# A change to a kernel

A Trainium2 kernel in Tile for eight cores. Each change is traced through the code before it is run; then its result is given, and at the end why.

## The inputs

From the reference program:

~~~python
kernel_name = 'mk_prb_d1_jaxref_r4_4adf6a'
~~~

The reference program's inputs, by name, type and shape, before any split over the cores:

~~~text
L0_attn_x: bfloat16 [1, 2048, 512]
L0_attn_x_q: bfloat16 [1, 1, 512]
L0_attn_x_k: bfloat16 [1, 1, 512]
L0_attn_x_v: bfloat16 [1, 1, 512]
L0_attn_Wq: bfloat16 [512, 512]
L0_attn_Wk: bfloat16 [512, 512]
L0_attn_Wv: bfloat16 [512, 512]
L0_attn_emb0: bfloat16 [1, 1, 512]
L0_attn_emb1: bfloat16 [1, 1, 512]
L0_ffn_Wr: bfloat16 [64, 512]
L0_ffn_router_bias: bfloat16 [64]
L0_ffn_affinity: bfloat16 [64, 4]
L0_ffn_te_W1: bfloat16 [256, 512]
L0_ffn_te_b1: bfloat16 [256]
L0_ffn_te_W2: bfloat16 [4, 256]
L0_ffn_te_b2: bfloat16 [4]
L0_ffn_Wg: bfloat16 [64, 512, 128]
L0_ffn_Wu: bfloat16 [64, 512, 128]
L0_ffn_Wd: bfloat16 [64, 128, 512]
L0_ffn_Sg: bfloat16 [2, 512, 512]
L0_ffn_Su: bfloat16 [2, 512, 512]
L0_ffn_Sd: bfloat16 [2, 512, 512]
~~~

## The kernel

This version passes the check below. Parts that the changes do not touch are left out, as marked.

~~~python
import numpy as np
import ml_dtypes
import concourse.bass as bass
from concourse import mybir
from concourse.kernels.custom_comms.mesh import (
    tile_mesh_allgather_device,
    tile_mesh_alltoall_device,
)
BF = mybir.dt.bfloat16
F32 = mybir.dt.float32
I32 = mybir.dt.int32
U32 = mybir.dt.uint32
ALU = mybir.AluOpType
ACTF = mybir.ActivationFunctionType
AX = mybir.AxisListType
ALL = [list(range(8))]
NT = 20
NTS = 16
CAP = 288
NX = NT - 8
T = 2048
TH = 0.001
def input_shard_spec():
    return {"L0_attn_x": (None, ("core_a", "core_b", "hbm"), None)}
def kernel(tc, ins, outs):
# ... lines 26 to 31 left out
    rows = lambda a: np.tile(np.asarray(a, dtype=np.float64)[None, :], (128, 1))
    neg = np.where(p_[None, :] >= p_[:, None], 0.0, -30000.0)
# ... lines 34 to 45 left out
    def build(parts, dt):
        off, o = {}, 0
        for n, a in parts:
            off[n] = (o, a.shape[1])
            o += a.shape[1]
        return off, np.concatenate([a for _, a in parts], 1).astype(dt)
# ... lines 52 to 57 left out
    xn_own_d = nc.dram_tensor("xn_own_d", [256, 512], BF)
    ret_d = nc.dram_tensor("ret_d", [8 * CAP, 512], BF)
    xn_all_d = ret_d[0:T, :]
    rcv_d = nc.dram_tensor("rcv_d", [8 * CAP + 128, 512], BF)
    from contextlib import ExitStack
    with ExitStack() as st:
        cst = st.enter_context(tc.tile_pool(name="cst", bufs=1))
        wk = st.enter_context(tc.tile_pool(name="wk", bufs=2))
        ps = st.enter_context(tc.tile_pool(name="ps", bufs=1, space=bass.MemoryType.PSUM))
        def ps1(tag, shape, dt=F32):
            return ps.tile(list(shape), dt, tag=tag, bufs=2 if tag in "Sg" else 1, name="ps" + tag)
        def psS(shape=(128, 512), dt=F32):
            return ps1("S", shape, dt)
        turn = [0]
        def psR(shape=(128, 512), dt=F32):
            turn[0] += 1
            return ps1("Sg"[turn[0] % 2], shape, dt)
        ET = mybir.EngineType
        with tc.manual_schedule():
            def after(dma, ev):
                tc.add_manual_dep(getattr(dma, "ins", dma), getattr(ev, "ins", ev).name, mybir.DependencyInfo(mybir.DependencyClass.Sync, mybir.DependencyReason.DATA), reason="keep the DMA rings short")
            cbt = cst.tile(list(cb.shape), BF, name="cbt")
            cft = cst.tile(list(cf.shape), F32, name="cft")
            B = lambda n: cbt[:, offb[n][0]:offb[n][0] + offb[n][1]]
            C = lambda n: cft[:, offf[n][0]:offf[n][0] + offf[n][1]]
            xo = cst.tile([128, 2, 512], BF, name="xo")
            Wr_n = cst.tile([64, 512], BF, name="Wr_n")
            te1_n = cst.tile([128, 2, 512], BF, name="te1_n")
            te2_n = cst.tile([4, 256], BF, name="te2_n")
            aff = cst.tile([128, 64, 4], BF, name="aff")
            b1 = cst.tile([128, 2], BF, name="b1")
            b2 = cst.tile([128, 4], BF, name="b2")
            rb = cst.tile([128, 64], BF, name="rb")
            bef = cst.tile([1, 1024], BF, name="bef")
            ownm = cst.tile([128, 16], F32, name="ownm")
            mix = cst.tile([128, 3, 4], BF, name="mix")
            wn = {c: cst.tile([128, 4, 512], BF, name="wn" + c) for c in "qkv"}
            def load_wn(c):
                return nc.sync.dma_start(out=wn[c][:], in_=ins["L0_attn_W" + c][:, :].rearrange("(o p) d -> p o d", p=128))
# ... lines 97 to 108 left out
            kbt = cst.tile([65, T], BF, name="kbt")
            qb = cst.tile([65, T], BF, name="qb")
            va = cst.tile([128, 16, 65], BF, name="va")
            zero = cst.tile([128, 512], BF, name="zero")
# ... lines 113 to 117 left out
            warm = cst.tile([1, 2], F32, name="warm")
            nc.gpsimd.memset(warm[:], 0.0)
            nc.scalar.activation(warm[:, 0:1], warm[:, 0:1], ACTF.Gelu)
            bs = cst.tile([128, 2, 6], F32, name="bs")
            mv = cst.tile([128, 2, 2], F32, name="mv")
# ... lines 123 to 126 left out
            rs = cst.tile([128, 2], F32, name="rs")
            ve = cst.tile([128, 2], F32, name="ve")
            nc.vector.tensor_scalar(ve[:], mv[:, :, 1], 1e-5, None, op0=ALU.add)
            mh = cst.tile([128, 2], F32, name="mh")
            nc.gpsimd.memset(mh[:], -0.5)
            nc.gpsimd.tensor_tensor(rs[:], ve[:], mh[:], op=ALU.pow)
            xn = cst.tile([128, 2, 512], BF, name="xn")
            for i in range(2):
                nc.vector.tensor_scalar(xn[:, i, :], xo[:, i, :], mv[:, i, 0:1], rs[:, i:i + 1], op0=ALU.subtract, op1=ALU.mult)
            xT = cst.tile([128, 4, 256], BF, name="xT")
# ... lines 137 to 144 left out
            WrT = cst.tile([128, 4, 64], BF, name="WrT")
            nc.vector.tensor_copy(WrT[:], pw[:])
            te1T = cst.tile([128, 4, 256], BF, name="te1T")
# ... lines 148 to 155 left out
            te2T = cst.tile([128, 2, 4], F32, name="te2T")
# ... lines 157 to 163 left out
            xms = cst.tile([128, 8], F32, name="xms")
            ev_xms = nc.vector.tensor_copy(xms[:], pm[:])
            xma = cst.tile([128, 8, 8], F32, name="xma")
# ... lines 167 to 172 left out
            emb = cst.tile([128, 2, 512], BF, name="emb")
            embh = cst.tile([128, 2, 64], BF, name="embh")
# ... lines 175 to 179 left out
            WgS = cst.tile([128, 2, 8, 4, 128], BF, name="WgS")
            WdS = cst.tile([128, 8, 512], BF, name="WdS")
            Sgu = cst.tile([128, 2, 2, 4, 512], BF, name="Sgu", tag="big0")
            Sg, Su = Sgu[:, 0], Sgu[:, 1]
            Sd = cst.tile([128, 2, 4, 512], BF, name="Sd")
            def load_w(w, h):
                nmn = ("Wg", "Wu")[w]
                return nc.sync.dma_start(out=WgS[:, w, h * 4:h * 4 + 4].rearrange("p e k f -> p e (k f)"), in_=ins["L0_ffn_" + nmn][bass.ds(pid * 8 + h * 4, 4), :, :].rearrange("e (p k) f -> p e (k f)", k=4))
            def load_d(h):
                return nc.sync.dma_start(out=WdS[:, h * 4:h * 4 + 4], in_=ins["L0_ffn_Wd"][bass.ds(pid * 8 + h * 4, 4), :, :].rearrange("e f d -> f e d"))
            def load_s(tl, nmn, i):
                return nc.sync.dma_start(out=tl[:, i], in_=ins["L0_ffn_" + nmn][i].rearrange("(k p) d -> p k d", p=128))
            tile_mesh_allgather_device(tc, xn_all_d, xn_own_d[:, :], replica_groups=ALL)
            xnT = cst.tile([128, 4, 257], BF, name="xnT")
            pt2 = psR((128, 4, 256), BF)
            for k in range(4):
                for i in range(2):
                    nc.tensor.transpose(pt2[:, k, i * 128:(i + 1) * 128], xn[:, i, k * 128:(k + 1) * 128], identb)
            nc.scalar.copy(xnT[:, :, 1:257], pt2[:])
            mixf = cst.tile([128, 3, 4], F32, name="mixf")
            nc.vector.tensor_copy(mixf[:], mix[:])
            D = cst.tile([128, 4, 256], BF, name="D")
            inT = cst.tile([128, 3, 4, 256], BF, name="inT")
            def mixin(ci):
                for k in range(4):
                    nc.scalar.activation(inT[:, ci, k, :], D[:, k, :], ACTF.Copy, scale=mixf[:, ci, k:k + 1])
            def mixadd(ci):
                nc.vector.tensor_add(inT[:, ci, :, :], inT[:, ci, :, :], xnT[:, :, 1:257])
            wT = {c: cst.tile([128, 4, 512], BF, name=f"wT{c}") for c in "qkv"}
            def wtrans(c):
                for h in range(2):
                    ptw = psR((128, 2, 512), BF)
                    for k in range(2):
                        for o in range(4):
                            nc.tensor.transpose(ptw[:, k, o * 128:(o + 1) * 128], wn[c][:, o, (2 * h + k) * 128:(2 * h + k + 1) * 128], identb)
                    nc.scalar.copy(wT[c][:, 2 * h:2 * h + 2, :], ptw[:])
            pr = ps1("o", [128, 3, 64])
            for k in range(4):
                nc.tensor.matmul(pr[:, 2, :], B("ones"), WrT[:, k, :], start=(k == 0), stop=(k == 3))
# ... lines 219 to 221 left out
            cs = cst.tile([128, 64], F32, name="cs")
            nc.vector.tensor_copy(cs[:], pr[:, 2, :])
            Lraw = cst.tile([128, 2, 64], F32, name="Lraw")
            nm = cst.tile([128, 2], F32, name="nm")
            nc.vector.tensor_scalar(nm[:], mv[:, :, 0], -1.0, None, op0=ALU.mult)
            for i in range(2):
                tmp = wk.tile([128, 64], F32, name="tmpl")
                nc.vector.scalar_tensor_tensor(tmp[:], cs[:], nm[:, i:i + 1], pr[:, i, :], op0=ALU.mult, op1=ALU.add)
                nc.vector.tensor_scalar(Lraw[:, i, :], tmp[:], rs[:, i:i + 1], None, op0=ALU.mult)
            LBr = cst.tile([128, 2, 64], F32, name="LBr")
# ... lines 232 to 234 left out
            xmT = cst.tile([128, 4], F32, name="xmT")
            nc.vector.tensor_reduce(out=xmT[:], in_=xma[:, :, 0:4].rearrange("p r k -> p k r"), axis=AX.X, op=ALU.add)
            xmh = cst.tile([128, 2, 4], BF, name="xmh")
            nc.vector.tensor_copy(xmh[:, 0, :], xmT[:])
            nc.vector.tensor_sub(xmh[:, 1, :], xmT[:], xmh[:, 0, :])
            prv = cst.tile([128, 4, 8], F32, name="prv")
            nc.vector.tensor_tensor(prv[:], xma[:, :, 4:8].rearrange("p r k -> p k r"), ownm[:, 8:16].unsqueeze(1).to_broadcast([128, 4, 8]), op=ALU.mult)
            with nc.allow_low_precision("one nonzero term"):
                nc.vector.tensor_reduce(out=xnT[:, :, 0], in_=prv[:], axis=AX.X, op=ALU.add)
            nc.vector.tensor_sub(D[:], xnT[:, :, 0:256], xnT[:, :, 1:257])
            ph = ps1("t", [128, 2])
            for o in range(2):
                for k in range(4):
                    for w in range(2):
                        nc.tensor.matmul(ph[:, o:o + 1], te1T[:, k, o * 128:(o + 1) * 128], xmh[:, w, k:k + 1], start=(k == 0 and w == 0), stop=(k == 3 and w == 1))
            h1 = cst.tile([128, 2, 128], F32, name="h1")
            for o in range(2):
                nc.scalar.activation(h1[:, o, :], ph[:, o:o + 1].to_broadcast([128, 128]), ACTF.Gelu, bias=b1[:, o:o + 1], scale=1.0 / T)
            pz = ps1("t", [128, 4])
            for o in range(2):
                nc.tensor.matmul(pz[:], h1[:, o, :], te2T[:, o, :], start=(o == 0), stop=(o == 1))
            nc.scalar.activation(warm[:, 1:2], warm[:, 1:2], ACTF.Exp)
            z = cst.tile([128, 4], F32, name="z")
            ev_z = nc.vector.tensor_add(z[:], pz[:], b2[:])
            zm = cst.tile([128, 4], F32, name="zm")
            nc.vector.tensor_reduce(out=zm[:, 0:1], in_=z[:], axis=AX.X, op=ALU.max, negate=True)
            nc.scalar.activation(z[:], z[:], ACTF.Exp, bias=zm[:, 0:1], accum_out=zm[:, 1:2])
            mixin(0)
            mixin(1)
            nc.vector.reciprocal(zm[:, 2:3], zm[:, 1:2])
            nc.vector.tensor_scalar(z[:], z[:], zm[:, 2:3], 0.5, op0=ALU.mult, op1=ALU.mult)
            dom = cst.tile([128, 64], F32, name="dom")
# ... lines 267 to 269 left out
            qks = cst.tile([128, 8, 256], BF, name="qks")
            qks4 = qks[:].rearrange("p (m two) t -> p two m t", two=2)
            def qk(ci, c, hs=None):
                for h in (range(2) if hs is None else hs):
                    pq = psR((128, 2, 256))
                    for m in range(2):
                        for k in range(4):
                            nc.tensor.matmul(pq[:, m, :], wT[c][:, k, (2 * h + m) * 128:(2 * h + m + 1) * 128], inT[:, ci, k, :], start=(k == 0), stop=(k == 3))
                    for two in range(2):
                        nc.scalar.copy(qks4[ci * 64:(ci + 1) * 64, two, 2 * h:2 * h + 2], pq[two * 64:(two + 1) * 64])
            LB = cst.tile([128, 2, 64], F32, name="LB")
            nc.vector.tensor_tensor(LB[:], LBr[:], bc2(dom[:]), op=ALU.add)
            v8 = cst.tile([128, 2, 8], F32, name="v8")
            rep = cst.tile([128, 2, 64], F32, name="rep")
            for i in range(2):
                nc.vector.max(v8[:, i, :], LB[:, i, :])
            nc.vector.memset(v8[:, :, 4:8], 3.0e38)
            for i in range(2):
                nc.vector.match_replace(out=rep[:, i, :], in_to_replace=v8[:, i, :], in_values=LB[:, i, :], imm_value=-3.0e38)
            M = cst.tile([128, 2, 64], BF, name="M")
            nc.vector.tensor_tensor(M[:], LB[:], rep[:], op=ALU.is_gt)
            pk = ps1("y", [128, 3, 64])
            for i in range(2):
                nc.tensor.matmul(pk[:, 0, :], B("ones"), M[:, i, :], start=(i == 0), stop=(i == 1))
            cown = cst.tile([1, 64], BF, name="cown")
            nc.scalar.copy(cown[:], pk[0:1, 0, :])
            mixadd(0)
            embm = cst.tile([128, 512], F32, name="embm")
            base = cst.tile([128, 2, 512], F32, name="base")
            cnt = cst.tile([1, 8, 64], BF, name="cnt")
# ... lines 300 to 302 left out
            for i in range(2):
                nc.gpsimd.tensor_tensor(base[:, i, :], embm[:], xo[:, i, :], op=ALU.add)
            nc.tensor.matmul(pk[:, 1, :], B("ustr"), M[:, 0, :], start=True, stop=True)
            nc.tensor.matmul(pk[:, 2, :], B("ones"), M[:, 0, :], start=True, stop=False)
            nc.tensor.matmul(pk[:, 2, :], B("ustr"), M[:, 1, :], start=False, stop=True)
            wtrans("k")
            pb = ps1("t", [128, 2, 64])
            inc = cst.tile([128, 2, 64], BF, name="inc")
            Mf = M[:].rearrange("p i e -> p (i e)")
            incf = inc[:].rearrange("p i e -> p (i e)")
            nc.vector.tensor_tensor_scan(incf, B("rm64"), Mf, 0.0, op0=ALU.mult, op1=ALU.add)
            rk = cst.tile([128, 3, 64], F32, name="rk")
# ... lines 315 to 323 left out
            A = cst.tile([128, 8, 256], BF, name="A", tag="te1T")
            tile_mesh_alltoall_device(tc, A[:], qks[:], "R p S t -> S p R t", replica_groups=ALL)
            loc = cst.tile([128, 64], F32, name="loc")
            nc.vector.tensor_tensor_scan(loc[:], B("rm8"), rk[:, 0, :], 0.0, op0=ALU.mult, op1=ALU.add)
            nc.vector.tensor_sub(loc[:], loc[:], rk[:, 0, :])
            Qp = cst.tile([128, 2, 64], F32, name="Qp")
            nc.vector.tensor_tensor(Qp[:], rk[:, 1:3, :], bc2(loc[:]), op=ALU.add)
            nc.vector.tensor_scalar(Qp[:], Qp[:], 511.0, -256.0, op0=ALU.min, op1=ALU.add)
            def pick(dst, src):
                for i in range(2):
                    for j in range(4):
                        junk = wk.tile([128, 64], F32, name="junk", bufs=4)
                        nc.vector.scalar_tensor_tensor(junk[:], inc[:, i, :], float(j + 1), src[:, i, :], op0=ALU.is_equal, op1=ALU.mult, accum_out=dst[:, i * 4 + j:i * 4 + j + 1])
            w8 = lambda n, dt=F32: cst.tile([128, 8], dt, name=n)
            nti = cst.tile([128, 2, 64], I32, name="nti")
# ... lines 339 to 341 left out
            ntx = cst.tile([128, 64], F32, name="ntx")
            nc.vector.tensor_scalar(ntx[:], nti[:, 1, :], -1.0, 0.0, op0=ALU.add, op1=ALU.max)
            gr = cst.tile([128, 2, 64], F32, name="gr")
            nc.vector.tensor_tensor(gr[:], rk[:, 1:3, :], bc2(pb[:, 0, :]), op=ALU.add)
            Xi = cst.tile([128, 64], F32, name="Xi")
            nc.vector.tensor_tensor_scan(Xi[:], B("rm8"), ntx[:], 0.0, op0=ALU.mult, op1=ALU.add)
            dd = cst.tile([128, 64], F32, name="dd")
            nc.vector.tensor_sub(dd[:], Xi[:], ntx[:])
            nc.vector.tensor_scalar(dd[:], dd[:], 40.0, 128.0, op0=ALU.min, op1=ALU.mult)
            nc.vector.tensor_add(dd[:], dd[:], C("dconst"))
            tt = cst.tile([128, 2, 64], F32, name="tt")
# ... lines 353 to 361 left out
            pji = cst.tile([128, 5, 8], I32, name="pji")
# ... lines 363 to 367 left out
            hl = cst.tile([128, 4, 8], F32, name="hl")
# ... lines 369 to 375 left out
            hb = cst.tile([128, 4, 8], BF, name="hb")
# ... lines 377 to 379 left out
            shg = cst.tile([128, 8, 256], BF, name="shg", tag="wTk")
            shu = cst.tile([128, 8, 2, 256], BF, name="shu")
            def shared_in(m):
                pg = psR((128, 2, 256))
                for w, tl in ((0, Sg), (1, Su)):
                    for k in range(4):
                        nc.tensor.matmul(pg[:, w, :], tl[:, m // 4, k, (m % 4) * 128:(m % 4 + 1) * 128], xnT[:, k, 1:257], start=(k == 0), stop=(k == 3))
                nc.scalar.activation(shg[:, m, :], pg[:, 0, :], ACTF.Tanh, scale=0.5)
                nc.scalar.copy(shu[:, m], pg[:])
            after(load_w(1, 0), ev_hl)
            oh0 = cst.tile([128, 8, 128], BF, name="oh0", tag="xn")
            oh = cst.tile([128, 2, 8, 128], BF, name="oh")
            hoh = cst.tile([128, 8, 8 * NT], BF, name="hoh", tag="bef")
            ptb = ps1("o", [128, 2, 8 * NT])
            b8 = lambda ap, n: ap.unsqueeze(2).to_broadcast([128, 8, n])
            nc.vector.tensor_tensor(oh0[:], B("iota128").unsqueeze(1).to_broadcast([128, 8, 128]), b8(hb[:, 1, :], 128), op=ALU.is_equal)
            for c in range(8):
                nc.scalar.activation(oh[:, 0, c, :], oh0[:, c, :], ACTF.Copy, scale=v1[:, c:c + 1])
            for c in range(8):
                nc.vector.tensor_scalar(hoh[:, c, :], C("iotahi"), hl[:, 0, c:c + 1], None, op0=ALU.is_equal)
            nc.vector.tensor_tensor(oh[:, 1], oh0[:], b8(hb[:, 3, :], 128), op=ALU.mult)
            Xo = cst.tile([128, 8, 8], F32, name="Xo")
            nc.vector.tensor_tensor(Xo[:], Xi[:].rearrange("p (c e) -> p e c", c=8), ownm[:, 0:8].unsqueeze(1).to_broadcast([128, 8, 8]), op=ALU.mult)
            Xow = w8("Xow")
            nc.vector.tensor_reduce(out=Xow[:], in_=Xo[:], axis=AX.X, op=ALU.add)
            tec = cst.tile([128, NX, 8], F32, name="tec")
            nc.vector.tensor_tensor(tec[:], C("iotx").unsqueeze(2).to_broadcast([128, NX, 8]), Xow[:].unsqueeze(1).to_broadcast([128, NX, 8]), op=ALU.is_ge)
# ... lines 407 to 411 left out
            tb = cst.tile([128, 8, 2, NT], BF, name="tb")
            ev_tb = nc.vector.tensor_copy(tb[:].rearrange("p s w n -> p w s n"), ptb[:].rearrange("p w (s n) -> p w s n", s=8))
            rt = cst.tile([128, 8, 2, NT], BF, name="rt")
            tile_mesh_alltoall_device(tc, rt[:].rearrange("p r v n -> p r (v n)"), tb[:].rearrange("p s v n -> p s (v n)"), "R p S f -> S p R f", replica_groups=ALL)
            Af = A[:].rearrange("p r t -> p (r t)")
            hold = cst.tile([128, T], BF, name="hold", tag="wnq")
            up = cst.tile([128, T], BF, name="up", tag="wnk")
# ... lines 419 to 421 left out
            wn_ = lambda n, dt=F32: cst.tile([128, NT], dt, name=n)
            nz = cst.tile([128, 8, NT], F32, name="nz")
            ev_nz = nc.vector.scalar_tensor_tensor(nz[:], rt[:, :, 0, :], 0.0, C("src256").unsqueeze(2).to_broadcast([128, 8, NT]), op0=ALU.not_equal, op1=ALU.mult)
            so, s1, s2, ab = wn_("so"), wn_("s1"), wn_("s2"), wn_("ab")
            nc.vector.tensor_reduce(out=so[:], in_=nz[:].rearrange("p r n -> p n r"), axis=AX.X, op=ALU.add)
            nc.vector.tensor_reduce(out=s1[:], in_=rt[:, :, 0, :].rearrange("p r n -> p n r"), axis=AX.X, op=ALU.add)
            nc.vector.scalar_tensor_tensor(ab[:], s1[:], -1.0, s1[:], op0=ALU.mult, op1=ALU.max)
            nc.vector.tensor_scalar(ab[:], ab[:], -1.0, 0.0, op0=ALU.add, op1=ALU.max)
            gidx, sidx = wn_("gidx", I32), wn_("sidx", I32)
            ev_g = nc.vector.tensor_tensor(gidx[:], ab[:], so[:], op=ALU.add)
# ... lines 432 to 435 left out
            vs = cst.tile([128, 2, 512], BF, name="vs", tag="xT")
            for i in range(2):
                pv_ = psR()
                for k in range(4):
                    nc.tensor.matmul(pv_[:], inT[:, 2, k, i * 128:(i + 1) * 128], wT["v"][:, k, :], start=(k == 0), stop=(k == 3))
                nc.scalar.activation(vs[:, i, :], pv_[:], ACTF.Tanh, scale=0.5)
            for m in range(1, 4):
                shared_in(m)
            xgs = []
            for s in range(NTS):
                xg = cst.tile([128, 512], BF, name=f"xg{s}")
                ev = nc.gpsimd.indirect_dma_start(out=xg[:], out_offset=None, in_=ret_d[:, :], in_offset=bass.IndirectOffsetOnAxis(ap=gidx[:, s:s + 1], axis=0))
                xgs.append(xg)
                if s == 7:
                    tile_mesh_alltoall_device(tc, va[:].rearrange("p (r i) f -> p r i f", i=2)[:, :, :, 0:64], vs[:], "R p i (S f) -> S p R i f", replica_groups=ALL)
                if s in (7, 9):
                    after(load_s((Sg, Su)[s == 9], ("Sg", "Su")[s == 9], 1), ev)
                if s in (11, 13):
                    after(load_s(Sd, "Sd", s == 13), ev)
            bits = cst.tile([128, T], BF, name="bits", tag="oh")
            for s in range(NTS, NT):
                xgs.append(cst.tile([128, 512], BF, name=f"xg{s}"))
            nc.vector.tensor_tensor_scan(bits[:], up[:], hold[:], -0.5, op0=ALU.max, op1=ALU.min)
            tef = cst.tile([128, NX], F32, name="tef")
            nc.vector.tensor_reduce(out=tef[:], in_=tec[:], axis=AX.X, op=ALU.add)
            xti = cst.tile([1, 1], I32, name="xti")
            nc.vector.tensor_scalar(xti[:], Xow[0:1, 7:8], float(NTS - 8), None, op0=ALU.is_gt)
            tei = cst.tile([128, NX], I32, name="tei")
            nc.vector.tensor_scalar(tei[:], tef[:], 7.0, None, op0=ALU.min)
            nc.vector.tensor_reduce(out=s2[:], in_=rt[:, :, 1, :].rearrange("p r n -> p n r"), axis=AX.X, op=ALU.add)
            nc.vector.scalar_tensor_tensor(s2[:], so[:], CAP / 256.0, s2[:], op0=ALU.mult, op1=ALU.add)
            neg_ = wn_("neg_")
# ... lines 468 to 473 left out
            def fT(s0, eng):
                pair = (s0, s0 + 1)
                ptx = ps1("t", [128, 2, 4, 128], BF)
                for b, s in enumerate(pair):
                    xgk = xgs[s][:].rearrange("s (p k) -> s k p", k=4)
                    for k in range(4):
                        nc.tensor.transpose(ptx[:, b, k, :], xgk[:, k, :], identb)
                xgT = wk.tile([128, 2, 4, 128], BF, name="xgT", bufs=2)
                eng(xgT[:, 0], ptx[:, 0])
                nc.scalar.copy(xgT[:, 1], ptx[:, 1])
                fst[s0] = xgT
            def fG(s0):
                pair = (s0, s0 + 1)
                xgT = fst[s0]
                pg = ps1("g", [128, 2, 2, 128])
                wdv = {}
                for b, s in enumerate(pair):
                    if s < 8:
                        wgv = lambda w, k: WgS[:, w, s, k, :]
                        wdv[s] = WdS[:, s, :]
                    else:
                        ev = xev[s - 8]
                        wgv = lambda w, k: WgS[:, w, bass.ds(ev, 1), k, :].rearrange("p a f -> p (a f)")
                        wdv[s] = WdS[:, bass.ds(ev, 1), :].rearrange("p a d -> p (a d)")
                    for w in range(2):
                        for k in range(4):
                            nc.tensor.matmul(pg[:, w, b, :], wgv(w, k), xgT[:, b, k, :], start=(k == 0), stop=(k == 3))
                th = wk.tile([128, 2, 128], F32, name="the", bufs=3)
                nc.scalar.activation(th[:], pg[:, 0], ACTF.Tanh, scale=0.5)
                fst[s0] = (pg, th, wdv)
            def fH(s0):
                pg, th, wdv = fst[s0]
                nc.vector.scalar_tensor_tensor(th[:], th[:], 1.0, pg[:, 0], op0=ALU.add, op1=ALU.mult)
                hT = wk.tile([128, 2, 128], BF, name="hT", bufs=3)
                nc.vector.tensor_tensor(hT[:], th[:], pg[:, 1], op=ALU.mult)
                fst[s0] = (hT, wdv)
            def fY(s0, eng):
                pair = (s0, s0 + 1)
                hT, wdv = fst[s0]
                py = ps1("y", [128, 2, 512])
                ye = wk.tile([128, 2, 512], BF, name="ye", bufs=3)
                for b, s in enumerate(pair):
                    nc.tensor.matmul(py[:, b, :], hT[:, b, :], wdv[s], start=True, stop=True)
                for b, s in enumerate(pair):
                    (nc.scalar.copy if b else eng)(ye[:, b, :], py[:, b, :])
                fst[s0] = ye
            def fS(s0):
                ye = fst[s0]
                for b, s in enumerate((s0, s0 + 1)):
                    ins_ = nc.gpsimd.indirect_dma_start(out=ret_d[:, :], out_offset=bass.IndirectOffsetOnAxis(ap=sidx[:, s:s + 1], axis=0), in_=ye[:, b, :], in_offset=None, bounds_check=8 * CAP - 1, oob_is_err=False)
                    ins_ = getattr(ins_, "ins", ins_)
                    if s:
                        tc.declare_no_dep(ins_, group="ret", reason="the slots of different tiles return to different rows")
                    tc.add_to_no_dep_group("ret", ins_)
            qt = qb[:].rearrange("p (g b i q) -> p g b i q", g=2, b=4, i=2)
            atts = [cst.tile([128, 8, 64], BF, name=f"att{i}") for i in range(2)]
            def score(i, g, jt):
                b0 = max(0, -((8 * g + i - jt) // 2))
                w = 512 - b0 * 128
                diag = 8 * g + 2 * b0 + i == jt
                pS = psR() if i else psS()
                nc.tensor.matmul(pS[:, 0:w], kbt[:, jt * 128:(jt + 1) * 128], qt[:, g, b0:4, i, :], start=True, stop=not diag)
                if diag:
                    nc.tensor.matmul(pS[:, 0:128], identb, B("neg"), start=False, stop=True)
                Pt = wk.tile([128, 512], BF, name="Pt", bufs=5)
                nc.scalar.activation(Pt[:, 0:w], pS[:, 0:w], ACTF.Exp, scale=4.0)
                return Pt, b0 * 128, w
            def value(i, g, jt, po, sc):
                Pt, lo, w = sc
                nc.tensor.matmul(po[:, lo:512], va[:, jt, :], Pt[:, 0:w], start=(jt == 0), stop=(jt == 8 * g + 6 + i))
            def norm_a(po):
                oT = wk.tile([65, 512], BF, name="oT")
                nc.vector.tensor_copy(oT[:], po[:])
                return oT
            def norm_b(i, g, oT):
                pot = psS((128, 4, 66), BF)
                for b in range(4):
                    nc.tensor.transpose(pot[:, b, 0:65], oT[:, b * 128:(b + 1) * 128], identb[0:65, 0:65])
                rd = wk.tile([128, 4], F32, name="rd")
                nc.vector.reciprocal(rd[:], pot[:, :, 64])
                nc.vector.tensor_scalar(rd[:], rd[:], 0.5, None, op0=ALU.mult)
                for b in range(4):
                    nc.vector.scalar_tensor_tensor(atts[i][:, g * 4 + b, :], pot[:, b, 0:64], rd[:, b:b + 1], dE[:], op0=ALU.mult, op1=ALU.mult)
            def attention(i):
                pend, tail = [], []
                for _ in range(1):
                    for g in range(2):
                        po = ps1("o", [65, 512])
                        for jt in range(8 * g + 7 + i):
                            pend.append((i, g, jt, po, score(i, g, jt)))
                            if len(pend) > 3:
                                v = pend.pop(0)
                                value(*v)
                                if tail and v[2] >= 1:
                                    norm_b(*tail.pop())
                                if v[2] == 8 * v[1] + 6 + v[0]:
                                    tail.append((v[0], v[1], norm_a(v[3])))
                            yield
                while pend:
                    v = pend.pop(0)
                    value(*v)
                if tail:
                    norm_b(*tail.pop())
                norm_b(i, 1, norm_a(po))
                yield
            units = [attention(i) for i in range(2)]
            def att_(n, i=0):
                for _ in range(n):
                    next(units[i], None)
            V_ = nc.vector.tensor_copy
            A_ = nc.scalar.copy
            xv = nc.values_load(xti[0:1, 0:1], engines=[ET.Pool], min_val=0, max_val=1)
            with tc.If(xv > 0):
                for s in range(NTS, NT):
                    nc.gpsimd.indirect_dma_start(out=xgs[s][:], out_offset=None, in_=ret_d[:, :], in_offset=bass.IndirectOffsetOnAxis(ap=gidx[:, s:s + 1], axis=0))
            hsT = cst.tile([128, 8, 256], BF, name="hsT", tag="wTq")
            def shared_h(m):
                nc.vector.scalar_tensor_tensor(hsT[:, m:m + 2, :], shg[:, m:m + 2, :], 1.0, shu[:, m:m + 2, 0, :], op0=ALU.add, op1=ALU.mult)
                nc.vector.tensor_tensor(hsT[:, m:m + 2, :], hsT[:, m:m + 2, :], shu[:, m:m + 2, 1, :], op=ALU.mult)
            fT(0, A_)
            nc.vector.tensor_copy(qb[0:64, :], bits[0:64, :])
            fG(0)
            fT(2, A_)
            fH(0)
            nc.vector.tensor_copy(kbt[0:64, :], bits[64:128, :])
            dE = cst.tile([128, 64], F32, name="dE")
            nc.vector.tensor_tensor(dE[:], embh[:, 1, :], embh[:, 0, :], op=ALU.subtract)
            am = cst.tile([128, 6], F32, name="am")
            def bits_max(q):
                nc.vector.tensor_reduce(out=am[:, 2 + q:3 + q], in_=bits[:, q * 512:(q + 1) * 512], axis=AX.X, op=ALU.max, apply_absolute_value=True)
            hm = cst.tile([128, 2, 8], I32, name="hm")
            ovf = w8("ovf")
            def ovf_bits():
                nc.vector.tensor_scalar(hm[:, 0, :], pji[:, 1, :], 63, None, op0=ALU.bitwise_and)
                nc.vector.tensor_scalar(hm[:, 1, :], pji[:, 1, :], 6, None, op0=ALU.arith_shift_right)
                nc.vector.tensor_scalar(ovf[:], hm[:, 0, :], float(NT), None, op0=ALU.is_ge)
                nc.vector.tensor_tensor(ovf[:], ovf[:], ovq[:], op=ALU.max)
                nc.vector.tensor_scalar(ovf[:], ovf[:], 1.0, None, op0=ALU.min)
            L = cst.tile([128, 2, 64], F32, name="L")
            nmx = cst.tile([128, 2, 4], F32, name="nmx")
            E = cst.tile([128, 2, 64], F32, name="E")
            sE = cst.tile([128, 2, 64], F32, name="sE")
            wj = w8("wj")
            def weights_a():
                nc.vector.tensor_tensor(L[:], Lraw[:], bc2(dom[:]), op=ALU.add)
                nc.vector.tensor_reduce(out=nmx[:, :, 0], in_=L[:], axis=AX.X, op=ALU.max, negate=True)
                for i in range(2):
                    nc.scalar.activation(E[:, i, :], L[:, i, :], ACTF.Exp, bias=nmx[:, i, 0:1], accum_out=nmx[:, i, 1:2])
                    nc.vector.scalar_tensor_tensor(sE[:, i, :], E[:, i, :], 1.0, M[:, i, :], op0=ALU.mult, op1=ALU.mult, accum_out=nmx[:, i, 2:3])
            bad = cst.tile([128, 3], BF, name="bad")
            def bad_a():
                nc.vector.tensor_reduce(out=am[:, 0:1], in_=ovf[:], axis=AX.X, op=ALU.max)
                nc.vector.tensor_reduce(out=am[:, 1:2], in_=am[:, 2:6], axis=AX.X, op=ALU.max)
                nc.vector.tensor_scalar(am[:, 1:2], am[:, 1:2], 0.5, 1.0, op0=ALU.is_le, op1=ALU.subtract)
                nc.vector.tensor_copy(bad[:, 0:1], am[:, 0:1])
                nc.vector.tensor_scalar(bad[:, 1:2], am[:, 1:2], -1.0, None, op0=ALU.mult)
                nc.vector.tensor_scalar(bad[:, 2:3], Xow[:, 7:8], float(NTS - 8), None, op0=ALU.is_gt)
            badi = cst.tile([1, 4], I32, name="badi")
            def bad_b():
                pbad = ps1("t", [1, 3])
                nc.tensor.matmul(pbad[:], B("ones")[:, 0:1], bad[:], start=True, stop=True)
                nc.vector.tensor_scalar(badi[:, 0:3], pbad[:], 0.0, None, op0=ALU.is_gt)
                with nc.allow_low_precision("flags"):
                    nc.vector.tensor_reduce(out=badi[:, 3:4], in_=pbad[:], axis=AX.X, op=ALU.max)
            nov, rrow = w8("nov"), w8("rrow")
            rri = w8("rri", I32)
            dg = cst.tile([128, 8, 128], BF, name="dg", tag="xn")
            def weights_c():
# ... lines 642 to 649 left out
                nc.vector.scalar_tensor_tensor(rrow[:], ovf[:], 16384.0, rrow[:], op0=ALU.mult, op1=ALU.add)
                nc.vector.tensor_scalar(rri[:], rrow[:], 8.0 * CAP, None, op0=ALU.min)
                for c in range(8):
                    nc.vector.tensor_scalar(dg[:, c, :], identb, wj[:, c:c + 1], None, op0=ALU.mult)
            def weights_b(i):
                for j in range(4):
                    junk = wk.tile([128, 64], F32, name="junk", bufs=4)
                    nc.vector.scalar_tensor_tensor(junk[:], inc[:, i, :], float(j + 1), sE[:, i, :], op0=ALU.is_equal, op1=ALU.mult, accum_out=wj[:, i * 4 + j:i * 4 + j + 1])
# ... lines 658 to 664 left out
                6: lambda: (bad_b(), shared_h(4)),
                7: lambda: weights_c(),
            }
            _, xev = nc.values_load_multi_w_load_instructions(tei[0:1, 0:NTS - 8], engines=[ET.PE], min_val=0, max_val=7, skip_runtime_bounds_check_because="tei counts the experts already passed, at least 0, and is clamped to 7")
            for k in range(8):
                s0 = 2 * k
                if k < 6:
                    fT(s0 + 4, V_)
                att_(1)
                ex[k]()
                if k < 7:
                    fG(s0 + 2)
                if k in (1, 3, 5, 7):
                    shared_in(4 + k // 2)
                else:
                    att_(1)
                fY(s0, V_)
                fS(s0)
                if k < 7:
                    fH(s0 + 2)
                att_(1)
            att_(100)
            pys = {}
            def shared_mm(i):
                py = pys[i] = ps1("t", [128, 512])
                for m in range(8):
                    nc.tensor.matmul(py[:], hsT[:, m, i * 128:(i + 1) * 128], Sd[:, m // 4, m % 4, :], start=(m == 0), stop=(m == 7))
            def shared_add(i):
                nc.vector.scalar_tensor_tensor(base[:, i, :], pys[i][:], 0.5, base[:, i, :], op0=ALU.mult, op1=ALU.add)
            shared_h(6)
            FIVE = [ET.PE, ET.Activation, ET.DVE, ET.SP, ET.Pool]
            bv = nc.values_load(badi[0:1, 3:4], engines=FIVE, min_val=0, max_val=128)
            with tc.If(bv > 0):
                bt = nc.values_load(badi[0:1, 2:3], engines=FIVE, min_val=0, max_val=1)
                with tc.If(bt > 0):
                    _, xe2 = nc.values_load_multi_w_load_instructions(tei[0:1, NTS - 8:NX], engines=[ET.PE], min_val=0, max_val=7, skip_runtime_bounds_check_because="tei counts the experts already passed, at least 0, and is clamped to 7")
                    xev = list(xev) + list(xe2)
                    for s in range(NTS, NT, 2):
                        fT(s, V_)
                        fG(s)
                        fH(s)
                        fY(s, V_)
                        fS(s)
                bq = nc.values_load(badi[0:1, 1:2], engines=FIVE, min_val=0, max_val=1)
                with tc.If(bq > 0):
                    mx = cst.tile([128, 16, 4], F32, name="mx")
                    nc.vector.memset(mx[:], -3.0e38)
                    fbt = cst.tile([128, 1792], BF, name="fbt", tag="wnq")
                    ml = cst.tile([128, 16, 65], BF, name="ml", tag="qks")
                    fw = fbt[:, 0:1024].rearrange("p (w k f) -> p w k f", w=2, k=4)
                    fd = fbt[:, 1024:1536]
                    fh = fbt[:, 1536:1792]
                    nc.vector.memset(ml[:], 0.0)
                    for tt_ in range(16):
                        for c in range(tt_ // 4 + 1):
                            w = min(512, (tt_ + 1) * 128 - c * 512)
                            diag = c == tt_ // 4
                            pS = psS()
                            nc.tensor.matmul(pS[:, 0:w], qb[0:64, tt_ * 128:(tt_ + 1) * 128], kbt[0:64, c * 512:c * 512 + w], start=True, stop=not diag)
                            if diag:
                                nc.tensor.matmul(pS[:, w - 128:w], B("neg"), identb, start=False, stop=True)
                            nc.vector.tensor_reduce(out=mx[:, tt_, c:c + 1], in_=pS[:, 0:w], axis=AX.X, op=ALU.max)
                    mx1 = cst.tile([128, 16], F32, name="mx1")
                    nc.vector.tensor_reduce(out=mx1[:], in_=mx[:], axis=AX.X, op=ALU.max)
                    nc.vector.tensor_scalar(ml[:, :, 64], mx1[:], -1.0, None, op0=ALU.mult)
                    for tt_ in range(16):
                        pS = psS()
                        nc.tensor.matmul(pS[0:65, 0:128], ml[:, tt_, :], identb, start=True, stop=True)
                        nc.vector.tensor_copy(qb[64:65, tt_ * 128:(tt_ + 1) * 128], pS[64:65, 0:128])
                    for g in range(2):
                        po = ps1("o", [65, 512])
                        for jt in range(8 * g + 7):
                            value(0, g, jt, po, score(0, g, jt))
                        norm_b(0, g, norm_a(po))
                bo = nc.values_load(badi[0:1, 0:1], engines=FIVE, min_val=0, max_val=1)
                with tc.If(bo > 0):
                    fL = cst.tile([128, 2, 64], F32, name="fL")
                    fE = cst.tile([128, 2, 64], F32, name="fE")
                    fn = cst.tile([128, 2, 4], F32, name="fn")
                    fo = cst.tile([128, 2, 64], F32, name="fo")
                    nc.vector.tensor_tensor(fL[:], Lraw[:], bc2(dom[:]), op=ALU.add)
                    nc.vector.tensor_reduce(out=fn[:, :, 0], in_=fL[:], axis=AX.X, op=ALU.max, negate=True)
                    for i in range(2):
                        nc.scalar.activation(fE[:, i, :], fL[:, i, :], ACTF.Exp, bias=fn[:, i, 0:1], accum_out=fn[:, i, 1:2])
                        nc.vector.scalar_tensor_tensor(fE[:, i, :], fE[:, i, :], 1.0, M[:, i, :], op0=ALU.mult, op1=ALU.mult, accum_out=fn[:, i, 2:3])
                    nc.vector.scalar_tensor_tensor(fn[:, :, 3], fn[:, :, 1], 1e-8, fn[:, :, 2], op0=ALU.mult, op1=ALU.add)
                    nc.vector.reciprocal(fn[:, :, 3], fn[:, :, 3])
                    nc.vector.memset(fo[:], 0.0)
                    for i in range(2):
                        for j in range(4):
                            c = i * 4 + j
                            nc.vector.scalar_tensor_tensor(fL[:, i, :], inc[:, i, :], float(j + 1), ovf[:, c:c + 1].to_broadcast([128, 64]), op0=ALU.is_equal, op1=ALU.mult)
                            nc.vector.tensor_add(fo[:, i, :], fo[:, i, :], fL[:, i, :])
                        nc.vector.scalar_tensor_tensor(fE[:, i, :], fE[:, i, :], fn[:, i, 3:4], fo[:, i, :], op0=ALU.mult, op1=ALU.mult)
                    ft = cst.tile([128, 256], F32, name="ft")
                    with tc.For_i(0, 64) as fe:
                        for w, nmn in ((0, "Wg"), (1, "Wu")):
                            nc.sync.dma_start(out=fw[:, w], in_=ins["L0_ffn_" + nmn][bass.ds(fe, 1), :, :].rearrange("e (k p) f -> p (e k) f", p=128))
                        nc.sync.dma_start(out=fd, in_=ins["L0_ffn_Wd"][bass.ds(fe, 1), :, :].rearrange("e f d -> f (e d)"))
                        pS = psS((128, 2, 256))
                        for w in range(2):
                            for k in range(4):
                                nc.tensor.matmul(pS[:, w, :], fw[:, w, k, :], xnT[:, k, 1:257], start=(k == 0), stop=(k == 3))
                        nc.scalar.activation(ft[:], pS[:, 0, :], ACTF.Tanh, scale=0.5)
                        nc.vector.scalar_tensor_tensor(ft[:], ft[:], 1.0, pS[:, 0, :], op0=ALU.add, op1=ALU.mult)
                        nc.vector.scalar_tensor_tensor(fh, ft[:], 0.5, pS[:, 1, :], op0=ALU.mult, op1=ALU.mult)
                        for i in range(2):
                            pS = psS()
                            nc.tensor.matmul(pS[:], fh[:, i * 128:(i + 1) * 128], fd, start=True, stop=True)
                            nc.vector.scalar_tensor_tensor(base[:, i, :], pS[:], fE[:, i, bass.ds(fe, 1)], base[:, i, :], op0=ALU.mult, op1=ALU.add)
            att_(4, 1)
            shared_mm(0)
            shared_add(0)
            att_(4, 1)
            atr = [cst.tile([128, 8, 64], BF, name=f"atr{i}") for i in range(2)]
            rgs = []
            rcv = rcv_d[0:8 * CAP, :]
            with tc.collective(replica_groups=ALL, shared_outs=[rcv, atr[0][:]], sems=2) as cc:
                inc0 = cc.remote_dma_broadcast_einops(rcv, ret_d[:, :], remote_sem=cc.sems[0], rearrange="R (S q) d -> S (R q) d", sizes={"q": CAP})
                inc1 = cc.remote_dma_broadcast_einops(atr[0][:], atts[0][:], remote_sem=cc.sems[1], rearrange="R P S F -> S P R F")
                cc.wait_inc(cc.sems[0], inc0, acquire=[rcv])
                for c in range(8):
                    rg = cst.tile([128, 512], BF, name=f"rg{c}", tag=f"xg{c}")
                    nc.gpsimd.indirect_dma_start(out=rg[:], out_offset=None, in_=rcv_d[:, :], in_offset=bass.IndirectOffsetOnAxis(ap=rri[:, c:c + 1], axis=0))
                    rgs.append(rg)
                cc.wait_inc(cc.sems[1], inc1, acquire=[atr[0][:]])
            shared_mm(1)
            shared_add(1)
            ga = cst.tile([128, 2, 2, 8, 256], BF, name="ga", tag="big0")
            gv = [[ga[:, i, h] for h in range(2)] for i in range(2)]
            outv = out[0].rearrange("(r i p) d -> p i r d", p=128, i=2)
            def combine(i):
                pf = ps1("y", [128, 512])
                for j in range(4):
                    c = i * 4 + j
                    nc.tensor.matmul(pf[:], dg[:, c, :], rgs[c][:], start=(j == 0), stop=(j == 3))
                nc.vector.tensor_add(base[:, i, :], base[:, i, :], pf[:])
            def fin_(i):
                fin = cst.tile([128, 512], BF, name=f"fin{i}")
                nc.vector.tensor_add(fin[:], base[:, i, :], atr[i][:].rearrange("p r f -> p (r f)"))
                return fin
            def send(cc, i, fin):
                for h in range(2):
                    cc.remote_dma_broadcast_einops(gv[i][h], fin[:, h * 256:(h + 1) * 256], remote_sem=cc.sems[h], repeat="R p d -> S p R d")
            def store(cc, i):
                for h in range(2):
                    cc.wait_inc(cc.sems[h], 16, acquire=[gv[i][h]])
                    nc.sync.dma_start(out=outv[:, i, :, h * 256:(h + 1) * 256], in_=gv[i][h])
# ... lines 813 to 815 left out
            att_(100, 1)
            with tc.collective(replica_groups=ALL, shared_outs=gv[0] + [atr[1][:]], sems=3) as cc:
                send(cc, 0, fin0)
                inc1 = cc.remote_dma_broadcast_einops(atr[1][:], atts[1][:], remote_sem=cc.sems[2], rearrange="R P S F -> S P R F")
# ... lines 820 to 822 left out
            fin1 = fin_(1)
            with tc.collective(replica_groups=ALL, shared_outs=gv[1], sems=2) as cc:
                send(cc, 1, fin1)
                store(cc, 1)
~~~

## The check

Each version is built for the chip and then run in the instruction-level simulator with its race detector on. The run must end, and the outputs must be finite and agree with the reference within bounds. A version can fail by a data race, a semaphore race, a deadlock, NaN or inf, wrong values, a read of memory that it has not written, or a refusal by the build. The simulator fills memory that was never written with NaN and refuses most reads of bytes that still belong to an earlier tile. Tile gives a tile its slot at its first write; tiles of one tag take their slots in the order in which the code first writes them, while other ready work may be reordered; a deadlock over slots is found when the kernel is built.

## Change 1, to the kernel above

~~~diff
--- before.py
+++ after.py
@@ -707,37 +707,46 @@
                         fS(s)
                 bq = nc.values_load(badi[0:1, 1:2], engines=FIVE, min_val=0, max_val=1)
                 with tc.If(bq > 0):
-                    mx = cst.tile([128, 16, 4], F32, name="mx")
-                    nc.vector.memset(mx[:], -3.0e38)
+                    wm = cst.tile([128, 2, 4096], BF, name="wm", tag="big0")
+                    mx = cst.tile([128, 4], F32, name="mx")
+                    ml = cst.tile([128, 65], BF, name="ml")
+                    nc.vector.memset(ml[:], 0.0)
+                    nc.vector.memset(wm[:, 0, 0:1920], 0.0)
+                    nc.vector.memset(wm[:, 0, 2048:4096], -30000.0)
+                    nc.vector.memset(wm[:, 1, 0:1920], -30000.0)
+                    nc.vector.memset(wm[:, 1, 2048:4096], 0.0)
+                    nc.vector.tensor_copy(wm[:, 1, 1920:2048], B("neg"))
+                    pS = psS()
+                    nc.tensor.matmul(pS[:, 0:128], B("neg"), identb, start=True, stop=True)
+                    nc.vector.tensor_copy(wm[:, 0, 1920:2048], pS[:, 0:128])
+                    with tc.For_i(0, 16) as ft_:
+                        for c in range(4):
+                            pS = psS()
+                            nc.tensor.matmul(pS[:], qb[0:64, bass.ds(ft_ * 128, 128)], kbt[0:64, c * 512:c * 512 + 512], start=True, stop=False)
+                            nc.tensor.matmul(pS[:], identb, wm[:, 0, bass.ds((15 - ft_) * 128 + c * 512, 512)], start=False, stop=True)
+                            nc.vector.tensor_reduce(out=mx[:, c:c + 1], in_=pS[:], axis=AX.X, op=ALU.max)
+                        nc.vector.tensor_reduce(out=ml[:, 64:65], in_=mx[:], axis=AX.X, op=ALU.max, negate=True)
+                        pS = psS()
+                        nc.tensor.matmul(pS[0:65, 0:128], ml[:], identb, start=True, stop=True)
+                        nc.vector.tensor_copy(qb[64:65, bass.ds(ft_ * 128, 128)], pS[64:65, 0:128])
+                    for g in range(2):
+                        po = ps1("o", [65, 512])
+                        nc.tensor.matmul(po[:], va[:, 0, :], zero[:], start=True, stop=False)
+                        with tc.For_i(0, 8 * g + 7) as fj:
+                            pS = psS()
+                            nc.tensor.matmul(pS[:], kbt[:, bass.ds(fj * 128, 128)], qt[:, g, :, 0, :], start=True, stop=False)
+                            nc.tensor.matmul(pS[:], identb, wm[:, 1, bass.ds((8 * g + 15 - fj) * 128, 1024)].rearrange("p (b two q) -> p b two q", two=2, q=128)[:, :, 0, :], start=False, stop=True)
+                            Pt = wk.tile([128, 512], BF, name="Pt", bufs=5)
+                            nc.scalar.activation(Pt[:], pS[:], ACTF.Exp, scale=4.0)
+                            nc.tensor.matmul(po[:], va[:, bass.ds(fj, 1), :].rearrange("p a f -> p (a f)"), Pt[:], start=False, stop=False)
+                        nc.tensor.matmul(po[:], va[:, 0, :], zero[:], start=False, stop=True)
+                        norm_b(0, g, norm_a(po))
+                bo = nc.values_load(badi[0:1, 0:1], engines=FIVE, min_val=0, max_val=1)
+                with tc.If(bo > 0):
                     fbt = cst.tile([128, 1792], BF, name="fbt", tag="wnq")
-                    ml = cst.tile([128, 16, 65], BF, name="ml", tag="qks")
                     fw = fbt[:, 0:1024].rearrange("p (w k f) -> p w k f", w=2, k=4)
                     fd = fbt[:, 1024:1536]
                     fh = fbt[:, 1536:1792]
-                    nc.vector.memset(ml[:], 0.0)
-                    for tt_ in range(16):
-                        for c in range(tt_ // 4 + 1):
-                            w = min(512, (tt_ + 1) * 128 - c * 512)
-                            diag = c == tt_ // 4
-                            pS = psS()
-                            nc.tensor.matmul(pS[:, 0:w], qb[0:64, tt_ * 128:(tt_ + 1) * 128], kbt[0:64, c * 512:c * 512 + w], start=True, stop=not diag)
-                            if diag:
-                                nc.tensor.matmul(pS[:, w - 128:w], B("neg"), identb, start=False, stop=True)
-                            nc.vector.tensor_reduce(out=mx[:, tt_, c:c + 1], in_=pS[:, 0:w], axis=AX.X, op=ALU.max)
-                    mx1 = cst.tile([128, 16], F32, name="mx1")
-                    nc.vector.tensor_reduce(out=mx1[:], in_=mx[:], axis=AX.X, op=ALU.max)
-                    nc.vector.tensor_scalar(ml[:, :, 64], mx1[:], -1.0, None, op0=ALU.mult)
-                    for tt_ in range(16):
-                        pS = psS()
-                        nc.tensor.matmul(pS[0:65, 0:128], ml[:, tt_, :], identb, start=True, stop=True)
-                        nc.vector.tensor_copy(qb[64:65, tt_ * 128:(tt_ + 1) * 128], pS[64:65, 0:128])
-                    for g in range(2):
-                        po = ps1("o", [65, 512])
-                        for jt in range(8 * g + 7):
-                            value(0, g, jt, po, score(0, g, jt))
-                        norm_b(0, g, norm_a(po))
-                bo = nc.values_load(badi[0:1, 0:1], engines=FIVE, min_val=0, max_val=1)
-                with tc.If(bo > 0):
                     fL = cst.tile([128, 2, 64], F32, name="fL")
                     fE = cst.tile([128, 2, 64], F32, name="fE")
                     fn = cst.tile([128, 2, 4], F32, name="fn")
~~~

### Trace

1. Hunk, in order.
 - Allocations: `wm` [128,2,4096] BF on tag `big0` is new. `mx` shrinks to [128,4] F32. `ml` shrinks to [128,65] BF and leaves tag `qks`.
 - Mask setup: five memsets or copies fill `wm`, and one matmul into a `psS` bank gives `neg` transposed.
 - Maxima: `For_i(0, 16)` replaces 16 unrolled query tiles. It uses dynamic slices of `qb` and `wm`, a reduce into `mx`, a reduce into `ml[:, 64:65]`, and a copy into row 64 of `qb`.
 - Attention: per `g`, a zeroing matmul opens `po` (tag `o`), `For_i(0, 8 * g + 7)` accumulates, and a closing zero matmul ends the group.
 - `fbt` and its views move into `tc.If(bo > 0)`, and the old unrolled code goes.

2. Space and slot of `wm`. `Sgu` is 2·2·4·512 = 8192 elements, `wm` is 2·4096 = 8192, and `ga` is 2·2·8·256 = 8192, so each is 16 KiB and the slot does not grow. Could `wm` overwrite live `Sgu`? The last readers are the `shared_in(4 + k // 2)` calls, with k=7 giving m=7, all before `att_(100)`. `Sg` and `Su` are not read after that; `shared_mm` reads `Sd`, a separate tile. Order of first writes on the tag is `Sgu`, `wm`, `ga`, and `ga` comes after the conditional. No later tile must be written for an earlier one to be released, so there is no cycle.

3. Is every byte of `wm` written before it is read? Plane 0: 0:1920 is zero, 1920:2048 is copied from `pS`, 2048:4096 is -30000. Plane 1: 0:1920 is -30000, 1920:2048 is `B("neg")`, 2048:4096 is zero. Both planes are fully covered.

4. Maximum loop, plane 0 at `(15 - ft_) * 128 + c * 512`, width 512.
 - ft_=0, c=0: 1920 to 2432. Key tile 0 gets the diagonal block and later keys get -30000.
 - ft_=0, c=3: 3456 to 3968, inside 4096.
 - ft_=7, c=1: 1024+512 = 1536 to 2048. Keys 512 to 895 get zero and keys 896 to 1023, which are tile 7, get the diagonal.
 - ft_=15, c=3: 1536 to 2048, where the last 128 keys are tile 15.
 The rows here are queries. `neg` is 0 where column ≥ row, so it is key by query; `matmul(pS, B("neg"), identb)` computes the transpose, as the Trainium skill's TensorE page defines a matmul as lhsT.T @ rhs. Orientation is right.

5. Attention loop, plane 1 at `(8 * g + 15 - fj) * 128`, width 1024, even blocks only. Block b lies at mask tile 15 + (8g+2b) - fj.
 - g=0, fj=0: b=0 is tile 15, the diagonal, and b=1 is tile 17, zero.
 - g=0, fj=6: b=3 is tile 15, diagonal; b=0 is tile 9, -30000.
 - g=1, fj=0: start 23·128 = 2944, end 3968, in bounds.
 - g=1, fj=14: b=3 is tile 15.
 The moving operand [128,4,128] matches 512 columns. Masked scores go through `Exp` at scale 4 to zero.

6. PSUM. Does the open group in `po` survive the loop's other groups? `po` is on tag `o`, while `pS` takes the two `S` slots, and two live tiles never share a bank. The PSUM page of the Trainium skill says `first_mm` clears bits over the output's bank, so `pS` starts do not touch `po`. The opening matmul with `zero` writes all 65 by 512 outputs as 0 and sets their bits; every later one adds, the last adding zero. It matters that the start flag stands outside the loop: inside, it would clear each trip.

7. Operands and ordering. `qb[64:65, bass.ds(...)]` is written from `pS[64:65, 0:128]`, the same partition, and later read through `qt`, a view of `qb`. The first loop reads only rows 0:64. `ml` columns 0:63 are zeroed before the loop and column 64 is rewritten each trip; the semaphores are Tile's. `mx[:, c:c + 1]` is filled for c=0 to 3 before its reduce. `zero` is allocated before; its write lies in left-out lines. `fbt` is first written by the `fw` DMAs inside the `bo` branch, so its move is harmless.

8. Builder checks on the new reduces. The line is `nc.vector.tensor_reduce(out=ml[:, 64:65], in_=mx[:], axis=AX.X, op=ALU.max, negate=True)`. `ml` is BF, so a reduction writes a 16-bit output directly. Is that accepted bare? Printed reduces with outputs other than F32 are two: `xnT[:, :, 0]` (BF, add) and `badi[:, 3:4]` (I32, max). Each stands in `with nc.allow_low_precision(...)`. The second is a maximum, so the guard is used for max as well as sums. All other printed reduces write F32: `xmT`, `zm`, `so`, `s1`, `s2`, `Xow`, `tef`, `am`, `nmx`, `fn`, and the old `mx` and `mx1`.

9. Does an enclosing context cover the new line? Its printed enclosers are `tc.If`, `tc.For_i`, `tc.manual_schedule()` and the `ExitStack` that enters the tile pools. The two guarded blocks each close after one statement. The removed code reduced into F32 `mx1` and converted by `tensor_scalar` into BF `ml`, which is not a reduction; that conversion is gone. The branch is traced at build whether or not `bq` is set, so run-time input cannot hide it. The Trainium skill does not say which reduces the check covers; the guarded max makes it likely that max is covered.

10. Weighing. Masks, bounds, slots and accumulation close. The one open place is the unguarded BF maximum in step 8, met while building and thus before any run. The forecast is a refusal by the build for a low-precision reduction output. Should the check cover sums alone, the version would be expected to pass, its riskiest access being `wm` on `big0`, closed by the last `shared_in` preceding the branch.

Verdict before the run: the build refuses it (chance of passing: 32 in 100).

### Result

The version passed the check.

## Why change 1 passed

A near version deadlocked:

~~~text
concourse.bass_interp.DeadlockException: Deadlock detected!
Tile wm_1637 (needed by I-1636, BassTileConditionalBlock from kernel.py::709) is waiting for a slot of tag 'WgS' of pool 'cst' (bufs=1); all of that tag's slots are held by WgS_232.
If the tiles on a line above must be live at the same time, raise bufs= for their tag or give some of them another tag.
Core 0, ins I-1752, InstTensorLoad from kernel.py::744 deadlocked waiting for instruction I-1636, BassTileConditionalBlock from kernel.py::709 to start in instruction I-1752
[cut]
~~~

From that version to this one:

~~~diff
--- before.py
+++ after.py
@@ -708,5 +708,5 @@
                 bq = nc.values_load(badi[0:1, 1:2], engines=FIVE, min_val=0, max_val=1)
                 with tc.If(bq > 0):
-                    wm = cst.tile([128, 2, 4096], BF, name="wm", tag="WgS")
+                    wm = cst.tile([128, 2, 4096], BF, name="wm", tag="big0")
                     mx = cst.tile([128, 4], F32, name="mx")
                     ml = cst.tile([128, 65], BF, name="ml")
~~~

The riskiest place is the slot of `wm`. It is first written inside `with tc.If(bq > 0):`, itself inside `with tc.If(bv > 0):`, and takes its slot from tag `big0`. That slot's holder is `Sgu`. Its last readers are the `shared_in(4 + k // 2)` calls, the last at k=7 with m=7, all issued before the outer conditional. `shared_mm` reads `Sd`, so `Sgu` can be released before either conditional, and the next tile on the tag, `ga`, is written after them.

The near version differs only in `tag="WgS"`. Its message says `wm_1637`, needed by the conditional block I-1636, waits for a slot held by `WgS_232`. `WgS` is still read by `fG(s)` under `with tc.If(bt > 0):`, within the same outer `If`. Likely its release falls only after that outer block, which cannot finish until `wm` has its slot. The message gives the holder and the waiter, not the reader. Being found while building, it puts no program on a chip.

The deciding rule, that a bufs=1 slot must be released before its next tile's first write, comes from the message. The unguarded bfloat16 maximum into `ml[:, 64:65]` also built, so it was no obstacle. Behaviour on a chip: not run.

The trace in hindsight. The inference begun in step 8 and drawn in steps 9 and 10 went wrong. Step 8 quoted `nc.vector.tensor_reduce(out=ml[:, 64:65], in_=mx[:], axis=AX.X, op=ALU.max, negate=True)` and noted the guard around the `badi[:, 3:4]` maximum, which step 9 took as making it likely that the builder demands one. A guard shows only that its author put it there. The name `allow_low_precision` does not say which operations the check covers, and a maximum accumulates nothing: it selects one value and rounds once on output. A sum, such as the one into `xnT[:, :, 0]`, is a likelier case for the guard. Step 9 rightly found no guard over the line, yet it still leaned on that one guarded maximum, and step 10 built its forecast on it.

Step 1 miscounts: `wm` is filled by four memsets and two copies, six writes, as step 3's own ranges show. The mask arithmetic of steps 4 and 5 recounts correctly. Step 2 reached the true risk and closed it with the right reader, though it did not ask what a reader inside the enclosing `If` would do to a release.

To carry over. When a tile inside a nested conditional reuses a bufs=1 tag whose earlier tile was written before the outermost enclosing conditional, find the last access to that earlier tile, read or write, and check that it too stands before the outermost enclosing conditional. Do not take one guarded maximum as evidence that an unguarded maximum will be refused.
